# A change to a kernel

A Trainium2 kernel in raw Bass. Each change is traced through the code before it is run; then its result is given, and at the end why.

## The inputs

From the reference program:

~~~python
kernel_name = 'mk_prb_d1_jaxref_r8_12df89'
_drawn_inputs = setup_inputs
def setup_inputs(seed: int=0):
    np.random.seed(seed)
    _w = jnp.asarray
    def _L0_attn_setup():
        import jax, jax.numpy as jnp
        import numpy as np
        B, T, C = (64, 32, 128)
        N_HEAD, HEAD_SIZE, KV_RANK = (16, 64, 128)
        BLOCK_SIZE = 32
        key = jax.random.key(seed)
        ks = jax.random.split(key, 5)
        HD = N_HEAD * HEAD_SIZE
        def init(k, shape):
            fan_in = shape[0]
            bound = 1.0 / np.sqrt(fan_in)
            return jax.random.uniform(k, shape, jnp.float32, -bound, bound)
        return {'x': jax.random.normal(ks[0], (B, T, C), jnp.float32), 'w_kv_down': init(ks[1], (C, KV_RANK)), 'w_kv_up': init(ks[2], (KV_RANK, 2 * HD)), 'w_q': init(ks[3], (C, HD)), 'w_out': init(ks[4], (HD, C))}
    _L0_attn_in = _L0_attn_setup()
    def _L0_ffn_setup():
        import jax, jax.numpy as jnp
        import numpy as np
        B, T, D, E, H = (8, 256, 128, 8, 32)
        LN_EPS = 1e-05
        key = jax.random.key(seed)
        ks = jax.random.split(key, 4)
        return {'x': jax.random.normal(ks[0], (B, T, D), dtype=jnp.float32), 'Wg': jax.random.normal(ks[1], (E, D), dtype=jnp.float32) * 0.02, 'ln_scale': jnp.ones((E, D), dtype=jnp.float32), 'ln_bias': jnp.zeros((E, D), dtype=jnp.float32), 'W1': jax.random.normal(ks[2], (E, D, H), dtype=jnp.float32) * 0.02, 'b1': jnp.zeros((E, H), dtype=jnp.float32), 'W2': jax.random.normal(ks[3], (E, H, D), dtype=jnp.float32) * 0.02, 'b2': jnp.zeros((E, D), dtype=jnp.float32)}
    _L0_ffn_in = _L0_ffn_setup()
    _d = {'L0_attn_x': _L0_attn_in['x'], 'L0_attn_w_kv_down': _L0_attn_in['w_kv_down'], 'L0_attn_w_kv_up': _L0_attn_in['w_kv_up'], 'L0_attn_w_q': _L0_attn_in['w_q'], 'L0_attn_w_out': _L0_attn_in['w_out'], 'L0_ffn_Wg': _L0_ffn_in['Wg'], 'L0_ffn_ln_scale': _L0_ffn_in['ln_scale'], 'L0_ffn_ln_bias': _L0_ffn_in['ln_bias'], 'L0_ffn_W1': _L0_ffn_in['W1'], 'L0_ffn_b1': _L0_ffn_in['b1'], 'L0_ffn_W2': _L0_ffn_in['W2'], 'L0_ffn_b2': _L0_ffn_in['b2']}
    _x0 = _d['L0_attn_x']
    _d['L0_attn_x'] = jax.random.normal(jax.random.fold_in(jax.random.key(seed), 1), (4, 512, 128), dtype=_x0.dtype)
    del _x0
    return _d
def setup_inputs(seed=0):
    import zlib
    import numpy as np
    out = dict(_drawn_inputs(seed))
    spreads = {'L0_ffn_ln_scale': (1.0, 0.6),
     'L0_ffn_ln_bias': (0.0, 0.8),
     'L0_ffn_b1': (0.0, 0.8),
     'L0_ffn_b2': (0.0, 0.1)}
    factors = {'L0_attn_w_q': 8.0, 'L0_ffn_W1': 4.001, 'L0_ffn_W2': 3.646}
    for name, (base, spread) in spreads.items():
        noise = np.random.default_rng([zlib.crc32(name.encode()), seed]).standard_normal(out[name].shape)
        drawn = base * np.exp(spread * noise) if base else spread * noise
        out[name] = jnp.asarray(drawn.astype(out[name].dtype))
    for name, factor in factors.items():
        out[name] = (out[name] * factor).astype(out[name].dtype)
    return out
~~~

## The kernel

This version passes the check below. Parts that the changes do not touch are left out, as marked.

~~~python
import concourse.bass as bass
from concourse import mybir
from contextlib import ExitStack
F32 = mybir.dt.float32
F32R = mybir.dt.float32r
BF16 = mybir.dt.bfloat16
ALU = mybir.AluOpType
ACT = mybir.ActivationFunctionType
P = 128
NEG = -1.0e30
LN_EPS = 1e-5
def attention_and_experts(nc, x, w_kv_down, w_kv_up, w_q, w_out, wg, ln_scale, ln_bias, w1, b1, w2, b2, out):
    B, T, C = x.shape
    HD = w_q.shape[1]
    E, _, HID = w1.shape
    DH = 64
    PAIRS = HD // P
    TT = T // P
    NT = B * TT
    TOK = B * T
    G = E * HID // P
    EG = E // G
    UNITS = PAIRS * B
    SCALE = float(DH) ** -0.5
    assert C == P and T == 512 and w_kv_down.shape[1] == P and B == 4
    with ExitStack() as ctx:
        def sb(name, shape, dt=F32):
            return ctx.enter_context(nc.sbuf_tensor(name, shape, dt))
        def bank(name):
            return ctx.enter_context(nc.psum_tensor(name, [P, 512], F32))
        def sem(name):
# ... lines 32 to 54 stand in the diff
        cols8 = sb("cols8", [P, 3, E])
        b1_rows = sb("b1_rows", [G, P])
        bias_h = sb("bias_h", [P, G])
        ident = sb("ident", [P, P])
# ... lines 59 to 65 stand in the diff
        nrm = sb("nrm", [P, 4, NT])
        logit = sb("logit", [P, NT, E])
        pick = sb("pick", [P, NT, E])
        best = sb("best", [P, 2, NT])
        QSM = [[sb(f"QSM{i}{h}", [P, 2, 512], F32R) for h in range(2)] for i in range(2)]
        QS = [[q[:, 0, :] for q in row] for row in QSM]
        QM = [[q[:, 1, :] for q in row] for row in QSM]
        KD = [[sb(f"KD{i}{h}", [P, 512], F32R) for h in range(2)] for i in range(2)]
        KL = [[sb(f"KL{i}{h}", [P, 512], F32R) for h in range(2)] for i in range(2)]
        PR = [[sb(f"PR{i}{h}", [P, 1280]) for h in range(2)] for i in range(2)]
        PS = [[sb(f"PS{i}{h}", [P, 384]) for h in range(2)] for i in range(2)]
        VS = [sb(f"VS{i}", [P, 512]) for i in range(4)]
        DG = [sb(f"DG{h}", [P, TT, P], F32R) for h in range(2)]
        mx = [sb(f"mx{h}", [P, TT]) for h in range(2)]
        scratch = sb("scratch", [P, 512])
        rden = sb("rden", [P, 512])
# ... lines 82 to 88 stand in the diff
        by = bank("by")
        d_x = [sem(f"d_x{b}") for b in range(B)]
        d_wd = sem("d_wd")
        d_kv = sem("d_kv")
# ... lines 93 to 99 stand in the diff
        d_out = [sem(f"d_out{i}") for i in range(2)]
# ... lines 101 to 132 stand in the diff
        s_x, v_x = sem("s_x"), sem("v_x")
        v_turn = sem("v_turn")
        g_d, s_m, a_m = sem("g_d"), sem("s_m"), sem("a_m")
        s_st, a_e = sem("s_st"), sem("a_e")
        g_turn = sem("g_turn")
        g_s1 = sem("g_s1")
        g_s = sem("g_s")
# ... lines 140 to 157 stand in the diff
            sp.dma_start(rows8[:, 2, :], ln_bias).then_inc(d_small, 16)
            sp.dma_start(b1_rows[:], b1.rearrange("(g e) h -> g (e h)", g=G)).then_inc(d_small, 16)
# ... lines 160 to 172 stand in the diff
                sp.wait_ge(s_v, B * p)
                sp.dma_start(w_v[:].bitcast(F32), w_all[:, p, 4:6, :].bitcast(F32)).then_inc(d_wv, 16)
# ... lines 175 to 181 stand in the diff
                sp.wait_ge(v_o, b + 1)
                sp.dma_start(out_v[:, b * TT:(b + 1) * TT, :],
                             res[b % 2][:].rearrange("p (t c) -> p t c", c=C)).then_inc(d_out[b % 2], 16)
            for i in range(2):
                sp.wait_ge(d_out[i], 16 * B // 2)
        @block.gpsimd
        def _(pool):
            done = [0]
            def ordered(ins):
                done[0] += 1
                ins.then_inc(g_step, 1)
                pool.wait_ge(g_step, done[0])
            ordered(nc.gpsimd.memset(ident[:], 0.0))
            nc.gpsimd.affine_select(out=ident[:], in_=ident[:], compare_op=ALU.not_equal, fill=1.0, base=0,
                                    pattern=[[-1, P]], channel_multiplier=1).then_inc(g_const, 1)
# ... lines 197 to 207 stand in the diff
                last = nc.gpsimd.memset(order[:, e:e + 1], float(E - e))
            ordered(last)
            for i in range(2):
                ordered(nc.gpsimd.memset(KL[i][0][DH:P, :].bitcast(F32), -1.0 / DH))
                last = nc.gpsimd.memset(KL[i][1][0:DH, :].bitcast(F32), -1.0 / DH)
                if i == 0:
# ... lines 214 to 219 stand in the diff
                nc.gpsimd.tensor_tensor(DG[h][:], ident[:].unsqueeze(1).to_broadcast([P, TT, P]),
                                        mx[h][:].unsqueeze(2).to_broadcast([P, TT, P]),
                                        ALU.mult).then_inc(g_d, 1)
            def sums(u, i, h):
                pr, ps = PR[i][h], PS[i][h]
                pool.wait_ge(a_e, 3 * (2 * u + h + 1))
                pool.sem_inc(g_turn, 1)
                base = 4 * (2 * u + h)
                for blocks in (pr[:, 0:1024].rearrange("p (k c) -> p k c", k=2)[:, :, 0:P],
                               pr[:, 896:1152].rearrange("p (k c) -> p k c", k=2)):
                    nc.gpsimd.affine_select(out=blocks, in_=blocks, compare_op=ALU.is_ge, fill=0.0, base=0,
                                            pattern=[[0, 2], [1, P]], channel_multiplier=-1).then_inc(g_s1, 1)
                pool.wait_ge(g_s1, base + 2)
                nc.gpsimd.tensor_tensor(ps[:, 0:384], pr[:, 128:512], pr[:, 512:896], ALU.add).then_inc(g_s1, 1)
                pool.wait_ge(g_s1, base + 3)
                nc.gpsimd.tensor_tensor(ps[:, 128:384], ps[:, 128:384], pr[:, 1024:1280], ALU.add).then_inc(g_s1, 1)
                pool.wait_ge(g_s1, base + 4)
                nc.gpsimd.tensor_tensor(ps[:, 256:384], ps[:, 256:384], pr[:, 896:1024], ALU.add).then_inc(g_s, 1)
            def step(u, i, first=False, more=True):
                if not first:
# ... lines 240 to 244 left out
            step(-1, 1, first=True)
            for b in range(B):
                step(b, b % 2)
            with pool.Fori(1, PAIRS - 1) as p:
                for b in range(B):
                    step(B * p + b, b % 2)
            for b in range(B):
# ... lines 252 to 278 stand in the diff
                    last = nc.scalar.activation(QSM[i][h][own, :, :],
                                                bq[own, :].unsqueeze(1).to_broadcast([DH, 2, 512]), ACT.Copy)
                last.then_inc(a_q, 1)
            def high_keys(u, i):
                act.wait_ge(s_k, u + 1)
                nc.scalar.activation(KD[i][0][0:DH, :], bk[0:DH, :], ACT.Copy)
                nc.scalar.activation(KD[i][0][DH:P, :], bk[0:DH, :], ACT.Copy)
                nc.scalar.activation(KD[i][1][0:DH, :], bk[DH:P, :], ACT.Copy)
                nc.scalar.activation(KD[i][1][DH:P, :], bk[DH:P, :], ACT.Copy).then_inc(a_k, 1)
            def values(u, s):
                act.wait_ge(s_v, u + 1)
                nc.scalar.activation(VS[s][:], by[:], ACT.Copy).then_inc(a_v, 1)
            def max_rows(u, i, h):
                act.wait_ge(s_m, 2 * u + h + 1)
                rows = slice(DH, P) if h == 0 else slice(0, DH)
                nc.scalar.activation(QM[i][h][rows, :], (be, bd)[h][rows, :], ACT.Copy).then_inc(a_m, 1)
            def exps(u, i, h):
                for n, (src, c0, w) in enumerate(((st_a, 0, 512), (st_b, 512, 512), (st_c, 1024, 256))):
                    act.wait_ge(s_st, 3 * (2 * u + h) + n + 1)
                    nc.scalar.activation(PR[i][h][:, c0:c0 + w], src[:, 0:w], ACT.Exp).then_inc(a_e, 1)
            def reciprocal(u):
                act.wait_ge(s_l, u + 1)
                if not isinstance(u, int) or u > 0:
                    act.wait_ge(v_r2, u)
                nc.scalar.activation(rden[:], bk[:], ACT.Ln).then_inc(a_r, 1)
                act.wait_ge(a_r, 2 * u + 1)
                nc.scalar.activation(rden[:], rden[:], ACT.Exp, scale=-1.0).then_inc(a_r, 1)
            def step(u, b, first=False, prev=True, more=True, far=True):
                i = b % 2
                if not first:
                    exps(u, i, 0)
                if prev:
                    reciprocal(u - 1)
                if more:
                    values(u + 1, (b + 1) % 4)
                if not first:
                    exps(u, i, 1)
                if far:
                    high_parts(u + 2, i)
                    high_keys(u + 2, i)
# ... lines 319 to 329 stand in the diff
                    step(B * p + b, b)
# ... lines 331 to 336 stand in the diff
            def ordered(ins):
# ... lines 338 to 417 stand in the diff
                    own = slice(0, DH) if h == 0 else slice(DH, P)
                    other = slice(DH, P) if h == 0 else slice(0, DH)
                    last = nc.vector.tensor_tensor(QS[i][h][other, :], bq[own, :], QS[i][h][own, :].bitcast(F32),
                                            ALU.subtract)
                last.then_inc(v_q, 1)
            def low_keys(u, i):
                dve.wait_ge(a_k, u + 1)
                for h in range(2):
                    own = slice(0, DH) if h == 0 else slice(DH, P)
                    last = nc.vector.tensor_tensor(KL[i][h][own, :], bk[own, :], KD[i][h][own, :].bitcast(F32),
                                                   ALU.subtract)
                last.then_inc(v_k, 1)
            def maxima(u, h):
                base = 3 * (2 * u + h)
                for n, parts in enumerate((((bd, 0, 3),), ((be, 0, 2), (be, 384, 0)), ((bd, 0, 1),))):
                    dve.wait_ge(s_x, base + n + 1)
                    dve.sem_inc(v_turn, 1)
                    for src, c0, j in parts:
                        w = P * (j + 1)
                        last = nc.vector.tensor_tensor_reduce(
# ... lines 438 to 444 stand in the diff
                    dve.wait_ge(v_n, u)
                nc.vector.tensor_tensor(scratch[:], bk[:], rden[:], ALU.mult).then_inc(v_r, 1)
                dve.wait_ge(v_r, u + 1)
                nc.vector.scalar_tensor_tensor(out=scratch[:], in0=scratch[:], scalar=2.0, in1=rden[:],
                                               op0=ALU.subtract, op1=ALU.mult).then_inc(v_r2, 1)
            def normalise(u, p, b):
                dve.wait_ge(v_r2, u + 1)
                dve.wait_ge(s_y, u + 1)
                nc.vector.scalar_tensor_tensor(out=yT[:, p, b * T:(b + 1) * T], in0=by[:], scalar=-1.0,
                                               in1=scratch[:], op0=ALU.mult, op1=ALU.mult).then_inc(v_n, 1)
            def step(u, p, b, first=False, norm=True, more=True, far=True):
# ... lines 456 to 462 left out
                    low_parts(u + 2, i)
                    low_keys(u + 2, i)
                if norm:
                    normalise(u - 1, p if b else p - 1, (b - 1) % B)
# ... lines 467 to 547 stand in the diff
                    last = mm(bq[:], w_qk[:, w, :], xx[:, c], start=n == 0, stop=n == 2)
                last.then_inc(s_q, 1)
            def project_k(p, b):
                c = slice(b * T, (b + 1) * T)
                for n, (w, xx) in enumerate(((2, xh), (2, xl), (3, xh))):
                    last = mm(bk[:], w_qk[:, w, :], xx[:, c], start=n == 0, stop=n == 2)
                last.then_inc(s_k, 1)
            def project_v(b):
                for j in range(TT):
                    c = slice(b * T + j * P, b * T + (j + 1) * P)
                    for n, (xx, w) in enumerate(((xh, 0), (xh, 1), (xl, 0))):
                        last = mm(by[:, j * P:(j + 1) * P], xx[:, c], w_v[:, w, :], start=n == 0, stop=n == 2)
                last.then_inc(s_v, 1)
            def score_piece(i, h, dst, parts):
                for c0, j in parts:
                    w = T - P * j
                    k = slice(j * P, (j + 1) * P)
                    mm(dst[:, c0:c0 + w], KD[i][h][:, k], QS[i][h][:, T - w:T], start=True, stop=False)
                    last = mm(dst[:, c0:c0 + w], KL[i][h][:, k], QM[i][h][:, T - w:T], start=False, stop=True)
                last.then_inc(s_st, 1)
            def all_scores(u, i, h):
                pe.wait_ge(a_m, 2 * u + h + 1)
                for n, (dst, parts) in enumerate(((st_a, ((0, 0),)), (st_b, ((0, 1), (384, 3))), (st_c, ((0, 2),)))):
                    s = 3 * (2 * u + h) + n - 2
                    if not isinstance(s, int) or s > 0:
                        pe.wait_ge(a_e, s)
                    score_piece(i, h, dst, parts)
            def max_piece(i, h, dst, parts):
                for c0, j in parts:
                    w = P * (j + 1)
                    last = mm(dst[:, c0:c0 + w], QS[i][h][:, j * P:(j + 1) * P], KD[i][h][:, 0:w], start=True, stop=True)
                last.then_inc(s_x, 1)
            def pv(b, j):
                i, s = b % 2, b % 4
                w = T - P * j
                c0 = (0, 512, 1024, 896)[j]
                for h in range(2):
                    last = mm(by[h * DH:(h + 1) * DH, P * j:T], VS[s][:, j * P + h * DH:j * P + (h + 1) * DH],
                              PR[i][h][:, c0:c0 + w], start=j == 0, stop=j == TT - 1)
                if j == TT - 1:
                    last.then_inc(s_y, 1)
            def denominators(b):
                i = b % 2
                for h in range(2):
                    mm(bk[h * DH:(h + 1) * DH, 0:P], ones[:], PR[i][h][:, 0:P], start=True, stop=True)
                    last = mm(bk[h * DH:(h + 1) * DH, P:T], ones[:], PS[i][h][:], start=True, stop=True)
                last.then_inc(s_l, 1)
            def spread_max(h):
                mm((be, bd)[h][:], ones_r[:], DG[h][:].rearrange("p t c -> p (t c)"), start=True, stop=True).then_inc(s_m, 1)
            def step(u, p, b, first=False, prev=True, more=True, far=True):
# ... lines 598 to 603 left out
                if prev:
                    if far or more:
                        pe.wait_ge(v_k, u + 2)
                    else:
                        pe.wait_ge(v_r, u - 1)
                    pe.wait_ge(g_s, 2 * u)
                    denominators(pb)
# ... lines 611 to 615 left out
                if not first:
                    all_scores(u, i, 1)
                if more:
                    pe.wait_ge(v_q, u + 2)
                    pe.wait_ge(v_k, u + 2)
                    if not first:
                        pe.wait_ge(a_m, 2 * u + 2)
                    max_piece(1 - i, 0, bd, ((0, 3),))
                    max_piece(1 - i, 0, be, ((0, 2), (384, 0)))
# ... lines 625 to 628 left out
                if more:
                    pe.wait_ge(v_x, 6 * (u + 1) + 1)
                    max_piece(1 - i, 0, bd, ((0, 1),))
                if far:
                    if prev:
                        pe.wait_ge(v_r, u)
                    project_k(fp, fb)
                if more:
                    pe.wait_ge(v_x, 6 * (u + 1) + 3)
                    max_piece(1 - i, 1, bd, ((0, 3),))
                    max_piece(1 - i, 1, be, ((0, 2), (384, 0)))
                if prev:
# ... lines 641 to 644 left out
                    pe.wait_ge(g_s, 2 * u)
                    pv(pb, 0)
                if more:
                    pe.wait_ge(v_x, 6 * (u + 1) + 4)
# ... lines 649 to 654 stand in the diff
                    spread_max(0)
                if prev:
                    pv(pb, 2)
                    pv(pb, 3)
                if more:
# ... lines 660 to 669 stand in the diff
                for b in range(B):
# ... lines 671 to 694 stand in the diff
def kernel(**inputs):
    import numpy as _np
    import concourse.bacc as _bacc
# ... lines 698 to 701 left out
    for name in _INS:
        a = _np.ascontiguousarray(inputs[name])
        arrays[f"in_{name}_dram"] = a
        args.append(nc.dram_tensor(f"in_{name}_dram", a.shape, _mybir.dt.from_np(a.dtype), kind="ExternalInput").ap())
    shape = inputs["L0_attn_x"].shape
    dt = _mybir.dt.from_np(_np.dtype("float32"))
    args.append(nc.dram_tensor("out_0_dram", shape, dt, kind="ExternalOutput").ap())
# ... lines 709 to 711 left out
~~~

## The check

Each version is built for the chip and then run in the instruction-level simulator with its race detector on. The run must end, and the outputs must be finite and agree with the reference within bounds. A version can fail by a data race, a semaphore race, a deadlock, NaN or inf, wrong values, a read of memory that it has not written, or a refusal by the build. The simulator fills memory that was never written with NaN and refuses most reads of bytes that still belong to an earlier tile.

## Change 1, to the kernel above

~~~diff
--- before.py
+++ after.py
@@ -32,23 +32,20 @@
             return ctx.enter_context(nc.semaphore(name))
         yT = sb("yT", [P, PAIRS, TOK])
         xn = yT[:, 7, :].rearrange("p (t c) -> p t c", c=C)
-        xhat = yT[:, 6, :].rearrange("p (t c) -> p t c", c=C)
         xnT = yT[:, 5, :]
-        xhatT = yT[:, 4, :]
         kv_up = yT[:, 3, :]
         wq_raw = yT[:, 2, 0:HD]
-        w1_sb, w1s, w1b = (yT[:, 2, HD + n * E * HID:HD + (n + 1) * E * HID].rearrange("p (e h) -> p e h", e=E)
-                           for n in range(3))
+        w1_sb, w1b = (yT[:, 2, HD + n * E * HID:HD + (n + 1) * E * HID].rearrange("p (e h) -> p e h", e=E)
+                      for n in range(2))
         x_sb = yT[:, 1, :].rearrange("p (t c) -> p t c", c=C)
-        mask_new = yT[0:E, 0, :]
         wd, wdT = yT[:, 2, TOK - 2 * P:TOK - P], yT[:, 2, TOK - P:TOK]
         xh = sb("xh", [P, TOK], F32R)
         xl = sb("xl", [P, TOK], F32R)
         w_all = sb("w_all", [P, PAIRS, 6, P], F32R)
         w_qk = sb("w_qk", [P, 4, P], F32R)
         w_v = sb("w_v", [P, 2, P], F32R)
-        gT = sb("gT", [P, G, TOK])
-        mask_kept = nc.dram_tensor("mask_kept", [E, TOK], F32).ap()
+        xhat = sb("xhat", [P, NT, C])
+        w1s = sb("w1s", [P, E, HID])
         w2_sb = sb("w2_sb", [P, G, C])
         b2_sb = sb("b2_sb", [E, C])
         rows8 = sb("rows8", [E, 3, C])
@@ -59,7 +56,7 @@
         neg_qk = sb("neg_qk", [P, 512])
         ones = sb("ones", [P, DH])
         ones_r = sb("ones_r", [P, P], F32R)
-        expand = sb("expand", [E, E * HID])
+        expand = sb("expand", [E, E * HID], F32R)
         order = sb("order", [P, E])
         stats = sb("stats", [P, NT, 6])
         mv = sb("mv", [P, NT, 2])
@@ -82,7 +79,10 @@
         wout_sb = PR[0][1][:, 0:PAIRS * C].rearrange("p (r c) -> p r c", c=C)
         x_again = [PR[0][0][:, 0:512], PR[0][0][:, 512:1024], VS[2][:], VS[0][:]]
         res = [VS[1], scratch]
-        maskT = xl[0:E, :].bitcast(F32)
+        maskT = xl[0:E, :]
+        folded = w_all[:].bitcast(F32).rearrange("p r w c -> p (r w c)")
+        gT = folded[:, 0:G * TOK].rearrange("p (g t) -> p g t", g=G)
+        xhatT = folded[:, G * TOK:(G + 1) * TOK]
         st_a, st_b, st_c = bank("st_a"), bank("st_b"), bank("st_c")
         bd, be = bank("bd"), bank("be")
         bq, bk = bank("bq"), bank("bk")
@@ -93,7 +93,6 @@
         d_wq = sem("d_wq")
         d_small = sem("d_small")
         d_late = sem("d_late")
-        d_mask = sem("d_mask")
         d_xa = [sem(f"d_xa{b}") for b in range(B)]
         d_wqk = sem("d_wqk")
         d_wv = sem("d_wv")
@@ -101,32 +100,13 @@
         g_const = sem("g_const")
         g_step = sem("g_step")
         v_step = sem("v_step")
-        p_wdT = sem("p_wdT")
-        v_wdT = sem("v_wdT")
-        p_fold = sem("p_fold")
-        a_fold = sem("a_fold")
-        v_fold = sem("v_fold")
-        v_var = sem("v_var")
-        a_std = sem("a_std")
-        v_xn = sem("v_xn")
-        p_xnT = sem("p_xnT")
-        a_xnT = sem("a_xnT")
-        v_xnT = sem("v_xnT")
+        p_wdT, a_wdT = sem("p_wdT"), sem("a_wdT")
+        p_fold, a_fold, v_fold = sem("p_fold"), sem("a_fold"), sem("v_fold")
+        v_var, a_log, a_std = sem("v_var"), sem("a_log"), sem("a_std")
+        v_xn, p_xnT, a_xh, a_xnT, v_xl = sem("v_xn"), sem("p_xnT"), sem("a_xh"), sem("a_xnT"), sem("v_xl")
         v_xhat = sem("v_xhat")
-        p_xhatT = sem("p_xhatT")
-        v_xhatT = sem("v_xhatT")
-        p_rows = sem("p_rows")
-        v_cols = sem("v_cols")
-        p_bias = sem("p_bias")
-        v_bias = sem("v_bias")
-        p_logit = sem("p_logit")
-        v_mask = sem("v_mask")
-        p_hid = sem("p_hid")
-        a_hid = sem("a_hid")
-        p_maskT = sem("p_maskT")
-        v_maskT = sem("v_maskT")
-        p_exp = sem("p_exp")
-        v_gm = sem("v_gm")
+        p_rows, v_cols, g_w1 = sem("p_rows"), sem("v_cols"), sem("g_w1")
+        p_logit, v_logit, v_pick = sem("p_logit"), sem("v_logit"), sem("v_pick")
         s_q, s_k, s_v = sem("s_q"), sem("s_k"), sem("s_v")
         a_q, a_k, a_v = sem("a_q"), sem("a_k"), sem("a_v")
         v_q, v_k = sem("v_q"), sem("v_k")
@@ -140,18 +120,24 @@
         s_y, s_l = sem("s_y"), sem("s_l")
         a_r, v_r, v_r2 = sem("a_r"), sem("v_r"), sem("v_r2")
         v_n = sem("v_n")
+        p_xhatT, v_xhatT = sem("p_xhatT"), sem("v_xhatT")
+        p_maskT, v_maskT = sem("p_maskT"), sem("v_maskT")
+        p_hid, a_hid = sem("p_hid"), sem("a_hid")
+        p_exp, v_gm = sem("p_exp"), sem("v_gm")
         s_o, v_o = sem("s_o"), sem("v_o")
         x_v = x.rearrange("b (j p) c -> p (b j) c", p=P)
         out_v = out.rearrange("b (j p) c -> p (b j) c", p=P)
         block = ctx.enter_context(nc.Block())
-        tbank = [st_a, st_b, st_c, by]
-        mbank = [bd, be, bq, bk]
+        tbank = [by, st_a, st_b, st_c]
+        mbank = [bd, bq, be, bk]
+        FOLDS = ((2, 0), (4, 0), (2, 4), (4, 4))
+        hbank = [bd, be, bq]
+        ebank = [st_a, st_b]
+        obank = [st_c, bk]
         @block.sync
         def _(sp):
-            sp.dma_start(wd, w_kv_down).then_inc(d_wd, 16)
             for b in range(B):
                 sp.dma_start(x_sb[:, b * TT:(b + 1) * TT, :], x_v[:, b * TT:(b + 1) * TT, :]).then_inc(d_x[b], 16)
-            sp.dma_start(kv_up, w_kv_up).then_inc(d_kv, 16)
             sp.dma_start(wq_raw, w_q).then_inc(d_wq, 16)
             sp.dma_start(rows8[:, 0, :], wg).then_inc(d_small, 16)
             sp.dma_start(rows8[:, 1, :], ln_scale).then_inc(d_small, 16)
@@ -160,13 +146,10 @@
             sp.dma_start(w1_sb, w1.rearrange("e d h -> d e h")).then_inc(d_small, 16)
             sp.dma_start(w2_sb[:], w2.rearrange("(g e) h c -> (e h) g c", g=G)).then_inc(d_late, 16)
             sp.dma_start(b2_sb[:], b2).then_inc(d_late, 16)
-            sp.wait_ge(v_maskT, B)
-            sp.dma_start(mask_kept, mask_new).then_inc(d_mask, 16)
-            sp.wait_ge(a_fold, 5)
-            sp.wait_ge(v_fold, 5)
+            sp.wait_ge(v_fold, 3)
             sp.dma_start(w_qk[:].bitcast(F32), w_all[:, 0, 0:4, :].bitcast(F32)).then_inc(d_wqk, 16)
             sp.dma_start(w_v[:].bitcast(F32), w_all[:, 0, 4:6, :].bitcast(F32)).then_inc(d_wv, 16)
-            sp.wait_ge(d_mask, 16)
+            sp.wait_ge(v_fold, 5)
             with sp.Fori(1, PAIRS) as p:
                 sp.wait_ge(s_k, B * p)
                 sp.dma_start(w_qk[:].bitcast(F32), w_all[:, p, 0:4, :].bitcast(F32)).then_inc(d_wqk, 16)
@@ -175,7 +158,6 @@
             sp.wait_ge(s_l, UNITS - 1)
             sp.wait_ge(s_y, UNITS - 1)
             sp.dma_start(wout_sb, w_out.rearrange("(r p) c -> p r c", p=P)).then_inc(d_late, 16)
-            sp.dma_start(maskT, mask_kept).then_inc(d_late, 16)
             for b in range(B):
                 sp.dma_start(x_again[b].rearrange("p (t c) -> p t c", c=C), x_v[:, b * TT:(b + 1) * TT, :]).then_inc(d_xa[b], 16)
             for b in range(B):
@@ -197,11 +179,13 @@
             ordered(nc.gpsimd.memset(neg_qk[:], 0.0))
             nc.gpsimd.affine_select(out=neg_qk[:, 384:512], in_=neg_qk[:, 384:512], compare_op=ALU.is_ge,
                                     fill=NEG, base=0, pattern=[[-1, P]], channel_multiplier=1).then_inc(g_const, 1)
-            ordered(nc.gpsimd.memset(expand[:], 0.0))
-            nc.gpsimd.affine_select(out=expand[:].rearrange("e (f h) -> e f h", f=E),
-                                    in_=expand[:].rearrange("e (f h) -> e f h", f=E),
-                                    compare_op=ALU.not_equal, fill=1.0, base=0,
-                                    pattern=[[-1, E], [0, HID]], channel_multiplier=1).then_inc(g_const, 1)
+            wide = scratch[0:E, 0:E * HID]
+            ordered(nc.gpsimd.memset(wide, 0.0))
+            ordered(nc.gpsimd.affine_select(out=wide.rearrange("e (f h) -> e f h", f=E),
+                                            in_=wide.rearrange("e (f h) -> e f h", f=E),
+                                            compare_op=ALU.not_equal, fill=1.0, base=0,
+                                            pattern=[[-1, E], [0, HID]], channel_multiplier=1))
+            nc.gpsimd.tensor_copy(expand[:], wide).then_inc(g_const, 1)
             nc.gpsimd.memset(ones[:], 1.0)
             nc.gpsimd.memset(ones_r[:].bitcast(F32), 1.0)
             for e in range(E):
@@ -214,6 +198,11 @@
                     ordered(last)
             last.then_inc(g_const, 1)
             pool.wait_ge(g_const, 4)
+            pool.wait_ge(d_small, 16 * 5)
+            pool.wait_ge(v_cols, 1)
+            for dst, a in ((w1s[:], 1), (w1b, 2)):
+                nc.gpsimd.tensor_tensor(dst, w1_sb, cols8[:, a, :].unsqueeze(2).to_broadcast([P, E, HID]),
+                                        ALU.mult).then_inc(g_w1, 1)
             nsum = [0]
             def diagonal(u, h):
                 pool.wait_ge(v_x, 3 * (2 * u + h + 1))
@@ -252,27 +241,31 @@
                 step(B * (PAIRS - 1) + b, b % 2, more=b < B - 1)
         @block.scalar
         def _(act):
-            for n in range(4):
+            nc.scalar.preload_act_table_set("natural_log_exp_and_others")
+            act.dma_start(wd, w_kv_down).then_inc(d_wd, 16)
+            act.dma_start(kv_up, w_kv_up).then_inc(d_kv, 16)
+            act.wait_ge(p_wdT, 1)
+            nc.scalar.activation(wdT, by[:, 0:P], ACT.Copy).then_inc(a_wdT, 1)
+            def rsqrt(k):
+                act.wait_ge(v_var, k + 1)
+                nc.scalar.activation(nrm[:, 1, :], nrm[:, 0, :], ACT.Ln).then_inc(a_log, 1)
+                act.wait_ge(a_log, k + 1)
+                nc.scalar.activation(nrm[:, 2, :], nrm[:, 1, :], ACT.Exp, scale=-0.5).then_inc(a_std, 1)
+            def high_folded(n):
                 act.wait_ge(p_fold, n + 1)
-                o = (2, 4)[n // 2]
-                dst = w_all[:, 4 * (n % 2):4 * (n % 2) + 4, o, :]
-                nc.scalar.activation(dst, mbank[n][:].rearrange("p (r c) -> p r c", c=P), ACT.Copy).then_inc(a_fold, 1)
+                o, r = FOLDS[n]
+                nc.scalar.activation(w_all[:, r:r + 4, o, :], mbank[n][:].rearrange("p (r c) -> p r c", c=P),
+                                     ACT.Copy).then_inc(a_fold, 1)
+            rsqrt(0)
             act.wait_ge(d_wq, 16)
             nc.scalar.activation(w_all[:, :, 0, :], wq_raw.rearrange("p (r c) -> p r c", c=P), ACT.Copy,
                                  scale=SCALE).then_inc(a_fold, 1)
-            for k in range(2):
-                act.wait_ge(v_var, k + 1)
-                nc.scalar.activation(nrm[:, 1, :], nrm[:, 0, :], ACT.Sqrt).then_inc(a_std, 1)
-                if k == 0:
-                    for b in range(B):
-                        act.wait_ge(p_xnT, b + 1)
-                        nc.scalar.activation(xh[:, b * T:(b + 1) * T], tbank[b][:], ACT.Copy).then_inc(a_xnT, 1)
-            act.wait_ge(v_bias, 1)
-            for n in range(G * B):
-                g, b = n // B, n % B
-                act.wait_ge(p_hid, n + 1)
-                nc.scalar.activation(gT[:, g, b * T:(b + 1) * T], mbank[n % 4][:], ACT.Gelu,
-                                     bias=bias_h[:, g:g + 1]).then_inc(a_hid, 1)
+            for n in range(4):
+                high_folded(n)
+            for b in range(B):
+                act.wait_ge(p_xnT, b + 1)
+                nc.scalar.activation(xh[:, b * T:(b + 1) * T], tbank[b][:], ACT.Copy).then_inc(a_xh, 1)
+                nc.scalar.activation(xnT[:, b * T:(b + 1) * T], tbank[b][:], ACT.Copy).then_inc(a_xnT, 1)
             def high_parts(u, i):
                 act.wait_ge(s_q, u + 1)
                 for h, own in enumerate((slice(0, DH), slice(DH, P))):
@@ -319,11 +312,12 @@
                 if more:
                     max_rows(u + 1, 1 - i, 0)
                     max_rows(u + 1, 1 - i, 1)
-            nc.scalar.preload_act_table_set("natural_log_exp_and_others")
             high_parts(0, 0)
             high_keys(0, 0)
             step(-1, 3, first=True, prev=False)
             for b in range(B):
+                if b == 2:
+                    rsqrt(1)
                 step(b, b, prev=b > 0)
             with act.Fori(1, PAIRS - 1) as p:
                 for b in range(B):
@@ -331,6 +325,11 @@
             for b in range(B):
                 step(B * (PAIRS - 1) + b, b, more=b < B - 1, far=b < B - 2)
             reciprocal(UNITS - 1)
+            for n in range(G * B):
+                b, g = n // G, n % G
+                act.wait_ge(p_hid, n + 1)
+                nc.scalar.activation(gT[:, g, b * T:(b + 1) * T], hbank[n % 3][:], ACT.Gelu,
+                                     bias=bias_h[:, g:g + 1]).then_inc(a_hid, 1)
         @block.vector
         def _(dve):
             done = [0]
@@ -338,80 +337,64 @@
                 done[0] += 1
                 ins.then_inc(v_step, 1)
                 dve.wait_ge(v_step, done[0])
-            dve.wait_ge(g_const, 4)
-            def layer_norm(k, src, dst, signal):
-                for t in range(NT):
+            def statistics(k, src, tiles):
+                for t in tiles:
                     if k == 0 and t % TT == 0:
                         dve.wait_ge(d_x[t // TT], 16)
                     last = nc.vector.bn_stats(stats[:, t, :], src[:, t, :])
                 ordered(last)
-                for t in range(NT):
+                for t in tiles:
                     last = nc.vector.bn_aggr(mv[:, t, :], stats[:, t, :])
                 ordered(last)
+            def variance():
+                nc.vector.tensor_scalar(nrm[:, 0, :], mv[:, :, 1], LN_EPS, None, ALU.add).then_inc(v_var, 1)
+            def newton(k):
                 var, r, t2 = nrm[:, 0, :], nrm[:, 2, :], nrm[:, 3, :]
-                nc.vector.tensor_scalar(var, mv[:, :, 1], LN_EPS, None, ALU.add).then_inc(v_var, 1)
                 dve.wait_ge(a_std, k + 1)
-                ordered(nc.vector.reciprocal(r, nrm[:, 1, :]))
                 ordered(nc.vector.tensor_tensor(t2, r, r, ALU.mult))
                 ordered(nc.vector.tensor_tensor(t2, t2, var, ALU.mult))
                 ordered(nc.vector.tensor_scalar(t2, t2, -0.5, 1.5, ALU.mult, ALU.add))
                 ordered(nc.vector.tensor_tensor(r, r, t2, ALU.mult))
-                for t in range(NT):
+            def low_folded(n):
+                dve.wait_ge(a_fold, n + 2)
+                o, r = FOLDS[n]
+                nc.vector.tensor_tensor(w_all[:, r:r + 4, o + 1, :], mbank[n][:].rearrange("p (r c) -> p r c", c=P),
+                                        w_all[:, r:r + 4, o, :].bitcast(F32), ALU.subtract).then_inc(v_fold, 1)
+            def normal(dst, src, tiles):
+                for t in tiles:
                     last = nc.vector.tensor_scalar(dst[:, t, :], src[:, t, :], mv[:, t, 0:1], nrm[:, 2, t:t + 1],
                                                    ALU.subtract, ALU.mult)
-                    if t == NT - 1:
-                        last.then_inc(signal, 1)
-                dve.wait_ge(signal, 1)
-            dve.wait_ge(p_wdT, 1)
-            nc.vector.tensor_copy(wdT, by[:, 0:P]).then_inc(v_wdT, 1)
-            layer_norm(0, x_sb, xn, v_xn)
-            for n in range(4):
-                dve.wait_ge(a_fold, n + 1)
-                o = (2, 4)[n // 2]
-                rs = slice(4 * (n % 2), 4 * (n % 2) + 4)
-                nc.vector.tensor_tensor(w_all[:, rs, o + 1, :], mbank[n][:].rearrange("p (r c) -> p r c", c=P),
-                                        w_all[:, rs, o, :].bitcast(F32), ALU.subtract).then_inc(v_fold, 1)
-            dve.wait_ge(a_fold, 5)
+                return last
+            statistics(0, x_sb, range(NT))
+            variance()
+            newton(0)
+            for b in range(B):
+                normal(xn, x_sb, range(b * TT, (b + 1) * TT)).then_inc(v_xn, 1)
+            dve.wait_ge(a_fold, 1)
             nc.vector.scalar_tensor_tensor(out=w_all[:, :, 1, :], in0=wq_raw.rearrange("p (r c) -> p r c", c=P),
                                            scalar=SCALE, in1=w_all[:, :, 0, :].bitcast(F32), op0=ALU.mult,
                                            op1=ALU.subtract).then_inc(v_fold, 1)
+            for n in range(4):
+                low_folded(n)
             for b in range(B):
                 c = slice(b * T, (b + 1) * T)
-                dve.wait_ge(a_xnT, b + 1)
-                nc.vector.tensor_tensor(xl[:, c], tbank[b][:], xh[:, c].bitcast(F32), ALU.subtract)
-                nc.vector.tensor_copy(xnT[:, c], tbank[b][:]).then_inc(v_xnT, 1)
-            layer_norm(1, xn, xhat, v_xhat)
+                dve.wait_ge(a_xh, b + 1)
+                nc.vector.tensor_tensor(xl[:, c], tbank[b][:], xh[:, c].bitcast(F32), ALU.subtract).then_inc(v_xl, 1)
             dve.wait_ge(p_rows, 1)
-            nc.vector.tensor_copy(cols8[:].rearrange("p a e -> p (a e)"), mbank[0][:, 0:3 * E]).then_inc(v_cols, 1)
-            dve.wait_ge(v_cols, 1)
-            dve.wait_ge(d_small, 16 * 5)
-            nc.vector.tensor_tensor(w1s, w1_sb, cols8[:, 1, :].unsqueeze(2).to_broadcast([P, E, HID]), ALU.mult)
-            nc.vector.tensor_tensor(w1b, w1_sb, cols8[:, 2, :].unsqueeze(2).to_broadcast([P, E, HID]),
-                                    ALU.mult).then_inc(v_cols, 1)
-            for b in range(B):
-                dve.wait_ge(p_xhatT, b + 1)
-                nc.vector.tensor_copy(xhatT[:, b * T:(b + 1) * T], tbank[b][:]).then_inc(v_xhatT, 1)
-            dve.wait_ge(p_bias, 1)
-            nc.vector.tensor_copy(bias_h[:], mbank[1][:, 0:G]).then_inc(v_bias, 1)
-            dve.wait_ge(p_logit, 1)
-            ordered(nc.vector.tensor_copy(logit[:].rearrange("p t e -> p (t e)"), mbank[2][:, 0:NT * E]))
-            ordered(nc.vector.tensor_reduce(best[:, 0, :], logit[:], mybir.AxisListType.X, ALU.max))
-            ordered(nc.vector.tensor_tensor(pick[:], logit[:], best[:, 0, :].unsqueeze(2).to_broadcast([P, NT, E]),
-                                            ALU.is_ge))
-            ordered(nc.vector.tensor_tensor(pick[:], pick[:], order[:].unsqueeze(1).to_broadcast([P, NT, E]),
-                                            ALU.mult))
-            ordered(nc.vector.tensor_reduce(best[:, 1, :], pick[:], mybir.AxisListType.X, ALU.max))
-            nc.vector.tensor_tensor(pick[:], pick[:], best[:, 1, :].unsqueeze(2).to_broadcast([P, NT, E]),
-                                    ALU.is_ge).then_inc(v_mask, 1)
-            for b in range(B):
-                dve.wait_ge(p_maskT, b + 1)
-                nc.vector.tensor_copy(mask_new[:, b * T:(b + 1) * T], tbank[b][0:E, :]).then_inc(v_maskT, 1)
-            for n in range(G * B):
-                g, b = n // B, n % B
-                dve.wait_ge(p_exp, n + 1)
-                dve.wait_ge(a_hid, n + 1)
-                c = gT[:, g, b * T:(b + 1) * T]
-                nc.vector.tensor_tensor(c, tbank[n % 4][:], c, ALU.mult).then_inc(v_gm, 1)
+            nc.vector.tensor_copy(cols8[:].rearrange("p a e -> p (a e)"), be[:, 0:3 * E]).then_inc(v_cols, 1)
+            def choose():
+                dve.wait_ge(p_logit, 1)
+                nc.vector.tensor_copy(bias_h[:], st_c[:, NT * E:NT * E + G])
+                nc.vector.tensor_copy(logit[:].rearrange("p t e -> p (t e)"), st_c[:, 0:NT * E]).then_inc(v_logit, 1)
+                dve.wait_ge(v_logit, 1)
+                ordered(nc.vector.tensor_reduce(best[:, 0, :], logit[:], mybir.AxisListType.X, ALU.max))
+                ordered(nc.vector.tensor_tensor(pick[:], logit[:], best[:, 0, :].unsqueeze(2).to_broadcast([P, NT, E]),
+                                                ALU.is_ge))
+                ordered(nc.vector.tensor_tensor(pick[:], pick[:], order[:].unsqueeze(1).to_broadcast([P, NT, E]),
+                                                ALU.mult))
+                ordered(nc.vector.tensor_reduce(best[:, 1, :], pick[:], mybir.AxisListType.X, ALU.max))
+                nc.vector.tensor_tensor(pick[:], pick[:], best[:, 1, :].unsqueeze(2).to_broadcast([P, NT, E]),
+                                        ALU.is_ge).then_inc(v_pick, 1)
             def low_parts(u, i):
                 dve.wait_ge(a_q, u + 1)
                 for h in range(2):
@@ -438,7 +421,6 @@
                             out=src[:, c0:c0 + w], in0=src[:, c0:c0 + w], in1=neg_qk[:, 512 - w:512], scale=1.0,
                             scalar=-3.0e38, op0=ALU.add, op1=ALU.max, accum_out=mx[h][:, j:j + 1])
                     last.then_inc(v_x, 1)
-            dve.wait_ge(d_mask, 16)
             def invert(u):
                 dve.wait_ge(a_r, 2 * u + 2)
                 if not isinstance(u, int) or u > 0:
@@ -467,81 +449,76 @@
             low_parts(0, 0)
             low_keys(0, 0)
             step(-1, 0, 3, norm=False)
+            choose()
             for b in range(B):
                 step(b, 0, b, norm=b > 0)
+                if b < 2:
+                    statistics(1, xn, range(b * NT // 2, (b + 1) * NT // 2))
+                if b == 1:
+                    variance()
+                if b == 2:
+                    newton(1)
+                if b >= 2:
+                    normal(xhat, xn, range((b - 2) * NT // 2, (b - 1) * NT // 2)).then_inc(v_xhat, 1)
             with dve.Fori(1, PAIRS - 1) as p:
                 for b in range(B):
                     step(B * p + b, p, b)
             for b in range(B):
                 step(B * (PAIRS - 1) + b, PAIRS - 1, b, more=b < B - 1, far=b < B - 2)
+            for b in range(B):
+                dve.wait_ge(p_xhatT, b + 1)
+                nc.vector.tensor_copy(xhatT[:, b * T:(b + 1) * T], (hbank + ebank)[b][:]).then_inc(v_xhatT, 1)
+            for b in range(B):
+                dve.wait_ge(p_maskT, b + 1)
+                nc.vector.tensor_copy(maskT[:, b * T:(b + 1) * T], (hbank + ebank)[b][0:E, :]).then_inc(v_maskT, 1)
             invert(UNITS - 1)
             normalise(UNITS - 1, PAIRS - 1, B - 1)
+            for n in range(G * B):
+                b, g = n // G, n % G
+                dve.wait_ge(p_exp, n + 1)
+                dve.wait_ge(a_hid, n + 1)
+                c = gT[:, g, b * T:(b + 1) * T]
+                nc.vector.tensor_tensor(c, ebank[n % 2][:], c, ALU.mult).then_inc(v_gm, 1)
             for b in range(B):
                 dve.wait_ge(s_o, b + 1)
                 if b >= 2:
                     dve.wait_ge(d_out[b % 2], 16)
                 dve.wait_ge(d_xa[b], 16)
-                nc.vector.tensor_tensor(res[b % 2][:], tbank[b][:], x_again[b], ALU.add).then_inc(v_o, 1)
+                nc.vector.tensor_tensor(res[b % 2][:], obank[b % 2][:], x_again[b], ALU.add).then_inc(v_o, 1)
         @block.tensor
         def _(pe):
             mm = nc.tensor.matmul
-            pe.wait_ge(g_const, 4)
+            pe.wait_ge(g_const, 1)
             pe.wait_ge(d_wd, 16)
             nc.tensor.transpose(by[:, 0:P], wd, ident[:]).then_inc(p_wdT, 1)
-            pe.wait_ge(v_wdT, 1)
+            pe.wait_ge(a_wdT, 1)
             pe.wait_ge(d_kv, 16)
             for n in range(4):
-                mm(mbank[n][:], wdT, kv_up[:, n * 512:(n + 1) * 512], start=True, stop=True).then_inc(p_fold, 1)
-            pe.wait_ge(v_xn, 1)
-            for b in range(B):
+                o, r = FOLDS[n]
+                c0 = (o - 2) // 2 * HD + r * P
+                mm(mbank[n][:], wdT, kv_up[:, c0:c0 + 512], start=True, stop=True).then_inc(p_fold, 1)
+            for b in range(B):
+                pe.wait_ge(v_xn, b + 1)
                 for j in range(TT):
                     last = nc.tensor.transpose(tbank[b][:, j * P:(j + 1) * P], xn[:, b * TT + j, :], ident[:])
                 last.then_inc(p_xnT, 1)
-            pe.wait_ge(v_fold, 4)
+            pe.wait_ge(v_fold, 5)
             pe.wait_ge(d_small, 16 * 5)
             for a in range(3):
-                last = nc.tensor.transpose(mbank[0][:, a * E:(a + 1) * E], rows8[:, a, :], ident[0:E, 0:E])
+                last = nc.tensor.transpose(be[:, a * E:(a + 1) * E], rows8[:, a, :], ident[0:E, 0:E])
             last.then_inc(p_rows, 1)
-            pe.wait_ge(v_cols, 1)
-            pe.wait_ge(v_xnT, B)
-            for t in range(NT):
-                last = mm(mbank[2][:, t * E:(t + 1) * E], xnT[:, t * P:(t + 1) * P], cols8[:, 0, :], start=True, stop=True)
-            last.then_inc(p_logit, 1)
-            pe.wait_ge(v_xhat, 1)
-            for b in range(B):
-                for j in range(TT):
-                    last = nc.tensor.transpose(tbank[b][:, j * P:(j + 1) * P], xhat[:, b * TT + j, :], ident[:])
-                last.then_inc(p_xhatT, 1)
-            pe.wait_ge(v_cols, 2)
-            for g in range(G):
-                mm(mbank[1][:, g:g + 1], w1b.rearrange("p e h -> p (e h)")[:, g * P:(g + 1) * P],
-                   ones[:, 0:1], start=True, stop=False)
-                last = mm(mbank[1][:, g:g + 1], b1_rows[:], ident[0:G, g:g + 1], start=False, stop=True)
-            last.then_inc(p_bias, 1)
-            pe.wait_ge(v_bias, 1)
-            pe.wait_ge(v_mask, 1)
-            for n in range(G * B):
-                g, b = n // B, n % B
-                if g == 0:
-                    pe.wait_ge(v_xhatT, b + 1)
-                if n >= 4:
-                    pe.wait_ge(a_hid, n - 3)
-                mm(mbank[n % 4][:], w1s.rearrange("p e h -> p (e h)")[:, g * P:(g + 1) * P],
-                   xhatT[:, b * T:(b + 1) * T], start=True, stop=True).then_inc(p_hid, 1)
-            for b in range(B):
-                for j in range(TT):
-                    last = nc.tensor.transpose(tbank[b][0:E, j * P:(j + 1) * P], pick[:, b * TT + j, :], ident[:])
-                last.then_inc(p_maskT, 1)
-            for n in range(G * B):
-                g, b = n // B, n % B
-                if n < B:
-                    pe.wait_ge(v_maskT, B)
-                else:
-                    pe.wait_ge(v_gm, n - 3)
-                mm(tbank[n % 4][:], expand[:, g * P:(g + 1) * P], mask_new[:, b * T:(b + 1) * T],
-                   start=True, stop=True).then_inc(p_exp, 1)
-            pe.wait_ge(v_gm, G * B)
-            pe.wait_ge(a_hid, G * B)
+            def logits():
+                pe.wait_ge(v_cols, 1)
+                pe.wait_ge(a_xnT, B)
+                pe.wait_ge(v_xl, B)
+                for t in range(NT):
+                    mm(st_c[:, t * E:(t + 1) * E], xnT[:, t * P:(t + 1) * P], cols8[:, 0, :], start=True, stop=True)
+                pe.wait_ge(g_w1, 2)
+                for g in range(G):
+                    c = st_c[:, NT * E + g:NT * E + g + 1]
+                    mm(c, w1b.rearrange("p e h -> p (e h)")[:, g * P:(g + 1) * P], ones[:, 0:1], start=True, stop=False)
+                    last = mm(c, b1_rows[:], ident[0:G, g:g + 1], start=False, stop=True)
+                last.then_inc(p_logit, 1)
             def project_q(p, b):
                 c = slice(b * T, (b + 1) * T)
                 for n, (w, xx) in enumerate(((0, xh), (0, xl), (1, xh))):
@@ -649,6 +626,8 @@
                     max_piece(1 - i, 1, bd, ((0, 1),))
                 if prev:
                     pv(pb, 1)
+                if first:
+                    logits()
                 if more:
                     pe.wait_ge(g_d, 2 * (u + 1) + 1)
                     pe.wait_ge(v_x, 6 * (u + 1) + 5)
@@ -660,10 +639,15 @@
                     pe.wait_ge(g_d, 2 * (u + 1) + 2)
                     pe.wait_ge(v_x, 6 * (u + 1) + 6)
                     spread_max(1)
+            pe.wait_ge(g_const, 4)
             pe.wait_ge(d_wqk, 16)
+            pe.wait_ge(v_xl, 1)
             project_q(0, 0)
             project_k(0, 0)
+            pe.wait_ge(v_cols, 1)
+            pe.wait_ge(v_xl, B)
             step(-1, -1, B - 1, first=True, prev=False)
+            pe.wait_ge(v_logit, 1)
             for b in range(B):
                 step(b, 0, b, prev=b > 0)
             with pe.Fori(1, PAIRS - 1) as p:
@@ -671,24 +655,60 @@
                     step(B * p + b, p, b)
             for b in range(B):
                 step(B * (PAIRS - 1) + b, PAIRS - 1, b, more=b < B - 1, far=b < B - 2)
+            tb = hbank + ebank
+            pe.wait_ge(v_xhat, 2)
+            for b in range(B):
+                if b == 3:
+                    pe.wait_ge(a_e, 6 * UNITS - 2)
+                for j in range(TT):
+                    last = nc.tensor.transpose(tb[b][:, j * P:(j + 1) * P], xhat[:, b * TT + j, :], ident[:])
+                last.then_inc(p_xhatT, 1)
+            pe.wait_ge(v_pick, 1)
+            for b in range(B):
+                pe.wait_ge(v_xhatT, b + 1)
+                for j in range(TT):
+                    last = nc.tensor.transpose(tb[b][0:E, j * P:(j + 1) * P], pick[:, b * TT + j, :], ident[:])
+                last.then_inc(p_maskT, 1)
+            def hidden(n):
+                b, g = n // G, n % G
+                if n >= 3:
+                    pe.wait_ge(a_hid, n - 2)
+                mm(hbank[n % 3][:], w1s[:].rearrange("p e h -> p (e h)")[:, g * P:(g + 1) * P],
+                   xhatT[:, b * T:(b + 1) * T], start=True, stop=True).then_inc(p_hid, 1)
+            for n in range(3):
+                pe.wait_ge(v_maskT, n + 1)
+                hidden(n)
             pe.wait_ge(g_s, 2 * UNITS)
+            pe.wait_ge(v_r, UNITS - 1)
+            denominators(B - 1)
             pe.wait_ge(v_n, UNITS - 1)
             for j in range(TT):
                 pv(B - 1, j)
-            pe.wait_ge(g_s, 2 * UNITS)
-            pe.wait_ge(v_r, UNITS - 1)
-            denominators(B - 1)
-            pe.wait_ge(d_late, 16 * 4)
+            pe.wait_ge(v_maskT, B)
+            for n in range(G * B):
+                b, g = n // G, n % G
+                if n >= 3:
+                    hidden(n)
+                if n >= 2:
+                    pe.wait_ge(v_gm, n - 1)
+                mm(ebank[n % 2][:], expand[:, g * P:(g + 1) * P], maskT[:, b * T:(b + 1) * T],
+                   start=True, stop=True).then_inc(p_exp, 1)
+            pe.wait_ge(d_late, 16 * 3)
             pe.wait_ge(v_n, UNITS)
-            for b in range(B):
+            pe.wait_ge(v_r, UNITS)
+            for b in range(B):
+                if b >= 2:
+                    pe.wait_ge(v_o, b - 1)
                 for j in range(TT):
                     c = slice(b * T + j * P, b * T + (j + 1) * P)
-                    dst = tbank[b][:, j * P:(j + 1) * P]
-                    mm(dst, maskT[:, c], b2_sb[:], start=True, stop=False)
+                    dst = obank[b % 2][:, j * P:(j + 1) * P]
+                    for r in range(PAIRS):
+                        mm(dst, yT[:, r, c], wout_sb[:, r, :], start=r == 0, stop=False)
+                    mm(dst, maskT[:, c].bitcast(F32), b2_sb[:], start=False, stop=False)
+                    if j == 0:
+                        pe.wait_ge(v_gm, G * (b + 1))
                     for g in range(G):
-                        mm(dst, gT[:, g, c], w2_sb[:, g, :], start=False, stop=False)
-                    for r in range(PAIRS):
-                        last = mm(dst, yT[:, r, c], wout_sb[:, r, :], start=False, stop=r == PAIRS - 1)
+                        last = mm(dst, gT[:, g, c], w2_sb[:, g, :], start=False, stop=g == G - 1)
                 last.then_inc(s_o, 1)
 _INS = ["L0_attn_x", "L0_attn_w_kv_down", "L0_attn_w_kv_up", "L0_attn_w_q", "L0_attn_w_out", "L0_ffn_Wg",
         "L0_ffn_ln_scale", "L0_ffn_ln_bias", "L0_ffn_W1", "L0_ffn_b1", "L0_ffn_W2", "L0_ffn_b2"]
~~~

### Trace

1. Hunks, in order (B=4, NT=16, G=2, UNITS=32).
- Allocation: `xhat`, `w1s` get their own tensors; `gT`, `mask_new`, `mask_kept` go.
- `expand` becomes F32R.
- `maskT` is an F32R view of `xl`; `gT`, `xhatT` alias `w_all`.
- Semaphores: `d_mask` goes; `a_wdT`, `a_log`, `a_xh`, `v_xl`, `g_w1`, `v_logit`, `v_pick` arrive.
- Banks: `tbank=[by,st_a,st_b,st_c]`, `mbank=[bd,bq,be,bk]`, `FOLDS`, `hbank`, `ebank`, `obank`.
- Sync: `wd`, `kv_up` loads leave; waits become `v_fold` 3 and 5; the mask round trip goes.
- Pool: `expand` is built in `scratch`; `w1s`, `w1b` products.
- Scalar: rsqrt by Ln/Exp, folds, two copies per `tbank[b]`, Gelu at the tail.
- Vector: layer norm split up, `choose`, `g_const` and `d_mask` waits removed, tail copies.
- Tensor: `logits` inside step -1; expert work and output after attention.

2. Space. `gT` freed 2×2048×4 = 16384 bytes per partition; `xhat` adds 8192 and `w1s` 1024. The total shrinks by 7168. `folded` has 8×6×128 = 6144 columns; `gT` takes 0:4096 and `xhatT` 4096:6144, an exact fit.

3. Operands. Pool reads `scratch`, `w1_sb`, `cols8`, all SBUF. The ACT-queue DMAs are plain F32 to F32 copies. The `ebank` matmul pairs F32R `expand` with F32R `maskT`, each written under that dtype by a `tensor_copy`; the `b2_sb` matmul uses `maskT[:, c].bitcast(F32)`. Each DVE op has at most one PSUM tensor input.

4. Folds. `a_fold` 1 is the `wq` copy, 2..5 are `high_folded(0..3)`, and `low_folded(n)` waits `n + 2`. `v_fold` 1 is the `wq` low part, 2..5 the low folds. `c0`: n=0 gives 0, n=1 gives 1024, n=2 gives 512, n=3 gives 1536, matching keys/values for pairs 0-3 then 4-7. At `v_fold` 3, slots 0..5 of pair 0 exist, which is what the first two DMAs read. ACT reads `mbank[n]` and DVE follows only after that same instruction's increment.

5. `by` start. PE writes `by[:, 0:P]`, ACT copies it on `p_wdT`, PE waits `a_wdT` before the fold matmuls and hence before the transposes into `tbank[0]`. Closed by `pe.wait_ge(a_wdT, 1)`.

6. Readers of `tbank[b]`. ACT, trip b=0: waits `p_xnT` 1, then
`activation(xh[...], tbank[b][:], ACT.Copy).then_inc(a_xh, 1)`, then
`activation(xnT[...], tbank[b][:], ACT.Copy).then_inc(a_xnT, 1)`.
DVE, trip b=0: `dve.wait_ge(a_xh, b + 1)`, then `tensor_tensor(xl[:, c], tbank[b][:], ...)`.
Does anything keep DVE's read of `by` apart from ACT's second read? DVE waits only on `a_xh`, raised by the first copy. ACT waits on neither `v_xl` nor any other DVE signal before the second copy. DVE's earlier waits (`a_fold` 5) precede both copies. Both reads cover 128 partitions × 512 columns, so every quadrant of the bank. The same holds for b=1 (`st_a`), b=2 (`st_b`), b=3 (`st_c`); at b=3, `a_xh` 4 releases DVE while the `xnT` copy that raises `a_xnT` 4 starts. Before the change ACT read the bank once and DVE waited on `a_xnT` for that read. The Trainium skill, "PSUM — Partial Sum Buffer", states that ScalarE and VectorE on one bank and quadrant at once collide even when both only read, raising an error and returning wrong data. The pair is unordered on every schedule: a PSUM bank conflict.

7. Removed `dve.wait_ge(g_const, 4)`. DVE uses `neg_qk` after `s_x`, `KL` after `a_k`, `order` after `p_logit`. All follow PE's `pe.wait_ge(g_const, 4)` before `project_q(0, 0)`. `scratch` is read by Pool's copy that raises `g_const` 3; DVE first writes it in `invert`, behind `a_r`, downstream of the same PE wait.

8. `be`, `bq`, `bk` reuse. The `rows8` transposes wait `v_fold` 5, covering all four `mbank` readers, and come before the projections. `max_piece` into `be` is held by `pe.wait_ge(v_cols, 1)`. The waits before `project_v` into `by` are left out of the listing.

9. `logits`. It waits `a_xnT` 4 and `v_xl` 4, so both readers of `st_c` are done. Columns 0:128 take single matmuls; columns 128 and 129 take start/stop pairs one after the other, so no group is open when the next start clears bits. `w1b` is covered by `g_w1` 2. Scores return to `st_c` after `pe.wait_ge(v_logit, 1)`, raised by the second of two DVE copies in a FIFO queue. A cycle? `choose` sits after DVE step -1, whose `low_keys(1)` needs `project_k`, issued before `logits`; Pool needs only `d_small` and `v_cols`. None forms.

10. Second layer norm. ACT `rsqrt(1)` before step 2 waits `v_var` 2, raised after DVE step 1, which needs ACT work of step 1 (`high_keys(3)`, `reciprocal(0)`). `newton(1)` waits `a_std` 2. Tiles: statistics 0:8 and 8:16; `normal` b=2 gives 0:8, b=3 gives 8:16; `v_xhat` ends at 2 as PE expects. `xn` in `yT[:, 7]` is overwritten only at p=7; `w1b` in `yT[:, 2]` only at p=2, long after `p_logit`. One Newton step follows Ln/Exp and squares its error.

11. Tail banks. `be`, `bd`: last ACT reads raise `a_m` 63 and 64, waited in `all_scores(31, h)`. `bq`: `v_q` 32 is waited in step 30. `st_a`: exp of unit 31, h=1, n=0 is 3×63+1 = 190 = `6 * UNITS - 2`. Mask transposes wait `v_xhatT` b+1; `hidden(0..2)` waits `v_maskT` n+1; `hidden(3)` into `bd` waits `a_hid` 1, `hidden(7)` into `be` waits 5 (n=4 used `be`). `ebank[1]` is `st_b`, whose exp (191) is covered by `g_s` 64, which needs `a_e` 192; the same covers `st_c`. `ebank` reuse: n=2 waits `v_gm` 1, n=7 waits 6. `bk` as `obank[1]` is released by `v_r` 32.

12. `w_all` alias. `xhatT` covers pair 7 (5376:6144), last read by the p=7 DMAs. The PE waits on `d_wqk` and `d_wv` inside `step` are left out of the listing.

13. Output. `d_late` now has three DMAs: 48, matching `16 * 3`. The first `wout_sb` matmul carries start; `v_gm` 2, 4, 6, 8 gate `gT`; b=2 waits `v_o` 1, b=3 waits 2. ACT's `reciprocal(31)` needs `s_l` 32, issued by PE after `hidden(2)` with no `a_hid` wait before it, so the tail drains.

14. Weighing. Apart from the left-out waits of steps 8 and 12, counts, aliases and banks close on printed lines except step 6, which lies in the prologue and is unordered whatever the timing, four times over. The remaining doubt is whether the detector reports two reads by different engines; the passing version serialises such reads elsewhere (`a_q`, `a_k`, `a_r`). The forecast is a PSUM bank conflict on `by` between ACT's `xnT` copy and DVE's `xl` subtraction at b=0.

Verdict before the run: it fails with a data race (chance of passing: 22 in 100).

### Result

The version failed with a data race.

~~~text
PsumBankConflict: PSUM bank conflict (core 0): DVE READ(by) and the earlier Activation READ(by) both use PSUM bank 7, partitions 0-31, and nothing orders them: the earlier instruction is Activation instruction #12 and engine DVE is only synchronized with Activation instructions through #11.
Prior Instruction I-594 : ACT Activation out=[dt.float32@yT_set+10240:[[16384, 128], [1, 512]]] in=[dt.float32@by_set:[[512, 128], [1, 512]], 0, 1, 0] func=ActivationFunctionType.Copy  update:S[a_xnT]++1
Current Instruction I-1191 : DVE TensorTensor wait:S[a_xh]>=1 out=[dt.float32r@xl_set:[[2048, 128], [1, 512]]] in=[dt.float32@by_set:[[512, 128], [1, 512]], dt.float32@xh_set:[[2048, 128], [1, 512]]] op=AluOpType.subtract  update:S[v_xl]++1
~~~

## Trying a fix

Step 6 found this fault: I-594, Activation instruction #12, is the `xnT` copy raising `a_xnT`; I-1191 is the `xl` subtraction, whose `S[a_xh]>=1` covers only #11. Both read `by`, bank 7. DVE needs the second copy's signal, for all four banks.

~~~diff
--- before.py
+++ after.py
@@ -379,5 +379,5 @@
             for b in range(B):
                 c = slice(b * T, (b + 1) * T)
-                dve.wait_ge(a_xh, b + 1)
+                dve.wait_ge(a_xnT, b + 1)
                 nc.vector.tensor_tensor(xl[:, c], tbank[b][:], xh[:, c].bitcast(F32), ALU.subtract).then_inc(v_xl, 1)
             dve.wait_ge(p_rows, 1)
~~~

`a_xnT` reaches b + 1 only after both ACT reads of `tbank[b]`, so the one wait closes all four pairs, and `v_xl` now also tells PE that both are over. Up to its last `xnT` copy ACT waits for nothing from this DVE loop, so no cycle forms, and four increments match the last wait of 4. `a_xh` merely loses its waiter. The risk is a fault in the rewritten tail or left-out step lines, hidden so far by this early stop. Chance of passing: 77 in 100.

The patched version passed the check.

The run confirms that one wait removes the conflict in the simulator; the patched version was not run on a chip. The patch cures the fault, since VectorE now reads each `tbank[b]` only after ScalarE's last read of it. It gives up only the overlap of the subtraction with the `xnT` copy of the same bank, which was the fault itself. `a_xh` is still raised and could be removed. No other place to mend shows in the printed lines.

## Why change 1 failed

The rule that decides the case comes from the Trainium skill, "PSUM — Partial Sum Buffer": two engines on one bank and quadrant at once collide, reads against reads included. In the starting kernel ScalarE read each bank once, and `dve.wait_ge(a_xnT, b + 1)` covered that read. A chip would be harmed too: by that page an overlap raises `PSUM_COLLISION` and the colliding readers mostly get wrong data (not run).

The trace in hindsight. Step 6 decided it and holds in its conclusion. One sentence of it overstates: ScalarE does wait on a VectorE signal before the second copy, `v_var` in `rsqrt(0)`, but that signal is raised before the subtraction and orders nothing here. The result settles step 14's doubt: the detector does report two reads by different engines. The same overlap on `st_a`, `st_b`, `st_c` for b=1..3 is not in the message; the repaired wait covers them. Steps 8 and 12 rested on left-out lines (waits before `project_v`, PE waits on `d_wqk` and `d_wv`); the patched version leaves those lines unchanged and passed in the simulator.

To carry over. When a change adds a second read of a PSUM bank on ScalarE or VectorE, check that the other engine's access to the same bank and quadrant is ordered against every one of these reads, because two engines reading one bank and quadrant also collide. An access meant to follow them must be ordered after the last read, and a wait that the first read's increment satisfies does not do that.
